# A change to a kernel

A Trainium2 kernel in raw Bass. Each change is traced through the code before it is run; then its result is given, and at the end why.

## The kernel

This version passes the check below. Parts that the changes do not touch are left out, as marked.

~~~python
from contextlib import ExitStack
import concourse.bass as bass
from concourse import mybir
ALU = mybir.AluOpType
ACT = mybir.ActivationFunctionType
F32 = mybir.dt.float32
F32R = mybir.dt.float32r
BF16 = mybir.dt.bfloat16
AX_X = mybir.AxisListType.X
P = 128
B, S, H = 8, 512, 512
NH, HD = 16, 32
KC = H // P
QB = S // P
HC = P // HD
NE, O = 8, 512
NT = B * S // P
NB = B * KC
UNITS = QB * 2
LEAD = 2
AHEAD = 3
STACK = 3 * HD
SHIFT_ROWS = 2
# ... lines 24 to 28 left out
def build(nc, x, ctxT, wqT, wkvT, woT, routerT, router_b, expertT, expert_b, out):
    ctx = ExitStack()
    with ctx:
        def sem(name):
            return ctx.enter_context(nc.semaphore(name))
        size = {F32: 4, F32R: 4, BF16: 2}
        start = (nc.sbuf_base + 63) // 64 * 64
        class Place:
            def __init__(self, at):
                self.at = at
            def __call__(self, name, shape, dtype, at=None):
# ... lines 40 to 42 left out
                if at is None:
                    at = self.at
# ... lines 45 to 47 left out
        keep = Place(start)
        ident = keep("ident", [P, P], F32)
        c_all = keep("c_all", [P, NT, NE], F32)
# ... lines 51 to 56 stand in the diff
        eps = keep("eps", [P, 1], F32)
        zero = keep("zero", [P, 1], F32)
        turn = keep("turn", [P, 1], F32)
        att = Place(keep.at)
# ... lines 61 to 64 left out
        xt = att("xt", [P, QB, H], F32)
        xnT_h = att("xnT_h", [P, KC, S], F32R)
        xnT_l = att("xnT_l", [P, KC, S], F32R)
        ctx_raw = att("ctx_raw", [P, S], F32)
# ... lines 69 to 71 left out
        v_sb = att("v_sb", [P, QB, H], F32)
        qk = att("qk", [P, 4, S], F32R)
        QH, QL, KH, KL = range(4)
        qk_st = [att(f"qk_st{i}", [P, 2, HC, S], F32R) for i in range(KC)]
        pT_at = att.at
        pT = [att(f"pT{kb}", [P, HC, S - kb * P], F32) for kb in range(QB)]
        pT_end = att.at
# ... lines 79 to 94 stand in the diff
        wo_raw = raw("wo_raw", [P, KC, H], F32)
        ffn = Place(keep.at)
# ... lines 97 to 121 left out
        nbias = ffn("nbias", [P, 2], F32)
# ... lines 123 to 131 left out
        bias = Place(logits_at)
# ... lines 133 to 142 left out
        x1 = nc.dram_tensor("x1", [NT * P, H], F32, kind="Internal").ap()
        pairs = [ctx.enter_context(nc.psum_tensor(f"pair{i}", [P, 2, 512], F32)) for i in range(2)]
# ... lines 145 to 154 stand in the diff
        best_ps = taken_ps[2]
# ... lines 156 to 164 stand in the diff
            y_mm acc y_out
        """.split()
        names += [f"raw{e}_in" for e in range(NE)]
        s = {n: sem(n) for n in names}
        def some(value):
            return not isinstance(value, int) or value > 0
        POOL_LO = 3
        COUNTS = NE
        SUMS = NE - 1
        FIRSTS = (NE - 1) * 3
        FIRST_GROUPS = ((1, 2), (3, 4), (5, 6), (7,))
        FIRST_DONE = (0, 6, 6, 12, 12, 18, 18, 21)
        def f32(ap):
            return ap.bitcast(F32)
        def three(pe, dst, lh, ll, rh, rl, start, stop):
            pe.matmul(dst, lh, rh, start=start, stop=False)
            pe.matmul(dst, lh, rl, start=False, stop=False)
            return pe.matmul(dst, ll, rh, start=False, stop=stop)
        def target(c, v):
            k = v + LEAD
# ... lines 185 to 214 stand in the diff
            body(0, True, True, True)
            with eng.Fori(1, B - 2) as b:
                body(b, False, True, True)
            body(B - 2, False, True, False)
            body(B - 1, False, False, False)
            epilogue()
        block = ctx.enter_context(nc.Block())
        @block.sync
        def _(sp):
            sp.dma_start(xt[:], x[0:S, :].rearrange("(i p) h -> p i h", p=P)).then_inc(s["x_in"], 16)
            sp.dma_start(ctx_raw[:], ctxT[0:P, :]).then_inc(s["ctx_in"], 16)
# ... lines 226 to 264 stand in the diff
                        for e in range(early):
                            sp.dma_start(w_raw[:, e], r_v[:, e]).then_inc(s[f"raw{e}_in"], 16)
            def load_block(t, i, name):
                if some(t * 16):
# ... lines 269 to 276 stand in the diff
                sp.dma_start(bias_raw[0:NE, :], router_b).then_inc(s["bias_in"], 16)
                for e in range(early, NE):
                    sp.dma_start(w_raw[:, e], r_v[:, e]).then_inc(s[f"raw{e}_in"], 16)
                load_block(1, 1, "xb_in")
                sp.wait_ge(s["bias_zero"], 1)
                for k in range(BIAS_PARTS):
# ... lines 283 to 298 stand in the diff
                        sp.wait_ge(s["hT_mm"], t + i + 1)
# ... lines 300 to 326 left out
        def _(pe):
            def freed(task, k):
                for name in {"Q": ("q_hi", "q_lo"), "K": ("k_hi", "k_lo"), "V": ("v_ok",),
                             "LNT": ("xT_hi", "xT_lo"), "WO": ("x1_ok",)}[task]:
                    pe.wait_ge(s[name], k + 1)
            def norm_turn(g, i, bank):
                pe.wait_ge(s["xn_ok"], g + 1)
                for k in range(KC):
                    mm = pe.transpose(j_ps[bank][:, k * P:(k + 1) * P], xt[:, i, k * P:(k + 1) * P], ident[:])
                mm.then_inc(s["xT_mm"], 1)
# ... lines 337 to 345 left out
            def keys(c, b, bank):
                if c == 0:
                    pe.wait_ge(s["ctx_split"], (b + 1) * 2)
                cols = slice(c * P, (c + 1) * P)
                three(pe, j_ps[bank][:], wkv_h[:, cols], wkv_l[:, cols], ctx_h[:], ctx_l[:], True, True)\
                    .then_inc(s["k_mm"], 1)
            def values(kb):
                rows = slice(kb * P, (kb + 1) * P)
# ... lines 354 to 368 stand in the diff
                u = n * UNITS + v
                i, pair = block_of(v), v % 2
# ... lines 371 to 391 stand in the diff
                w = S - kb * P
                if v == 0:
                    pe.wait_ge(s["rows_in"], (n + 1) * (16 * SHIFT_ROWS))
                if some(u):
                    pe.wait_ge(s["exps"], u)
                for j in range(2):
                    hh = 2 * pair + j
# ... lines 399 to 401 left out
            def values_of(n, c, b, kb):
                pe.wait_ge(s["causal"], n * UNITS + 2 * kb + 2)
                pe.wait_ge(s["v_ok"], b * QB + kb + 1)
                if kb == 0:
                    if some(n):
# ... lines 407 to 420 stand in the diff
                    freed("LNT", i - 2)
                norm_turn(i, i, i % 2)
            pe.wait_ge(s["w_hi"], 1)
            pe.wait_ge(s["w_lo"], 1)
# ... lines 425 to 436 left out
            pe.wait_ge(s["const_mask"], 3)
            for v in range(UNITS):
                scores(0, 0, v)
            turn_maxima(0, 0)
# ... lines 441 to 448 stand in the diff
            pe.wait_ge(s["w_hi"], 3)
# ... lines 450 to 502 stand in the diff
                pe.wait_ge(s[ok], t + 1)
# ... lines 504 to 589 left out
        def _(act):
# ... lines 591 to 593 left out
            def turned_tokens(g, i, bank):
                act.wait_ge(s["xT_mm"], g + 1)
                act.activation(xnT_h[:, :, i * P:(i + 1) * P], j_ps[bank][:].rearrange("p (k q) -> p k q", k=KC), ACT.Copy)\
                    .then_inc(s["xT_hi"], 1)
            def hi_of(n, part, name, bank):
                act.wait_ge(s[name + "_mm"], n + 1)
                if some(n * (16 * STACK_DMAS)):
                    act.wait_ge(s["stacked0"], n * (16 * STACK_DMAS))
# ... lines 602 to 618 stand in the diff
            for i in range(1, QB):
                turned_tokens(i, i, i % 2)
            hi_of(0, KH, "k", 0)
            hi_of(0, QH, "q", 1)
# ... lines 623 to 660 stand in the diff
                    if e == 1:
                        hi_block(0, 0, "hT_mm", "lg_mm", "hT_hi")
            def hi_block(t, i, mm, used, hi):
                act.wait_ge(s[mm], t + 1)
# ... lines 665 to 702 left out
            def normed(t, i):
                act.wait_ge(s["ln2_nb"], t - 1)
                act.activation(xb[i][:], xb[i][:], ACT.Identity, scale=rstd[:, i:i + 1], bias=nbias[:, i:i + 1])\
                    .then_inc(s["hn_ok"], 1)
# ... lines 707 to 767 left out
        def _(dve):
# ... lines 769 to 776 left out
            def normed(g, slot, src, dst, name, ok):
                dve.wait_ge(s[name + "_rs"], (g + 1) * 2)
                dve.tensor_scalar(dst, src, moments[:, slot, 0:1], rstd[:, slot:slot + 1], ALU.subtract, ALU.mult)\
                    .then_inc(s[ok], 1)
            def lo_weight(k, dst, src, hi):
                dve.wait_ge(s["w_hi"], k + 1)
                dve.tensor_tensor(dst[:], src[:], f32(hi[:]), ALU.subtract).then_inc(s["w_lo"], 1)
            def block_statistics(b, i):
                if i == 0:
                    dve.wait_ge(s["x_in"], (b + 1) * 16)
                statistics(b * QB + i, i, xt[:, i, :], "ln")
                mean_variance(b * QB + i, i, "ln")
            def norm_block(i):
                normed(i, i, xt[:, i, :], xt[:, i, :], "ln", "xn_ok")
            def turned_tokens(g, i, bank):
                dve.wait_ge(s["xT_hi"], g + 1)
                cols = slice(i * P, (i + 1) * P)
                dve.tensor_tensor(xnT_l[:, :, cols], j_ps[bank][:].rearrange("p (k q) -> p k q", k=KC),
                                  f32(xnT_h[:, :, cols]), ALU.subtract).then_inc(s["xT_lo"], 1)
            def lo_of(n, part, name, bank):
                dve.wait_ge(s[name + "_hi"], n + 1)
                full, hi = j_ps[bank], f32(qk[:, part - 1])
                if name == "q":
                    dve.scalar_tensor_tensor(qk[:, part], full[:], SCALE, hi, ALU.mult, ALU.subtract)\
                        .then_inc(s["q_lo"], 1)
                else:
                    dve.tensor_tensor(qk[:, part], full[:], hi, ALU.subtract).then_inc(s["k_lo"], 1)
            def maxima(n, c, v):
# ... lines 805 to 809 left out
                at = 2 * pair * QB + i
                dve.tensor_reduce(nmax[:, c % 2, at:at + QB + 1:QB], s_ps[:, :, 0:(i + 1) * P], AX_X, ALU.max, negate=True)\
                    .then_inc(s["negmax"], 1)
            def lo_shift(n):
                dve.wait_ge(s["nm_hi"], n + 1)
                if some(n * (16 * SHIFT_ROWS)):
# ... lines 816 to 834 stand in the diff
            norm_block(1)
# ... lines 836 to 849 left out
            lo_shift(0)
# ... lines 851 to 888 stand in the diff
                norm2(0, 0)
                residual(B - 1, 0, 0)
# ... lines 891 to 914 left out
            def split_bias():
# ... lines 916 to 922 left out
                dve.tensor_copy(bias_parts[rows, 1, :], bias_rest[rows, :]).then_inc(s["bias_split"], 1)
                dve.wait_ge(s["bias_split"], 2)
# ... lines 925 to 931 stand in the diff
                at = t * STEPS
# ... lines 933 to 1074 left out
                    dve.tensor_tensor(xb[i][:], b_ps[:], xb[i][:], ALU.add).then_inc(s["acc"], 1)
# ... lines 1076 to 1109 left out
        def _(pool):
# ... lines 1111 to 1130 left out
                pool.tensor_tensor(ctx_h[:], ctx_raw[:], zero[:].broadcast_to([P, S]), ALU.add).then_inc(s["ctx_split"], 1)
                pool.wait_ge(s["ctx_split"], b * 2 + 1)
                pool.tensor_tensor(ctx_l[:], ctx_raw[:], f32(ctx_h[:]), ALU.subtract).then_inc(s["ctx_split"], 1)
            def constants():
                pool.tensor_tensor(ident_r[:], ident[:], zero[:].broadcast_to([P, P]), ALU.add).then_inc(s["const_mask"], 1)
                pool.tensor_tensor(mask_r[:], mask_raw[:], zero[:].broadcast_to([P, P]), ALU.add).then_inc(s["const_mask"], 1)
                rows = slice(STACK, STACK + SHIFT_ROWS)
                pool.wait_ge(s["const_mask"], 3)
                for k, st in enumerate(qk_st):
# ... lines 1140 to 1153 stand in the diff
                    pool.wait_ge(s[NORMED[name]], g + 1 - SLOTS[name])
                r = rstd[:, slot:slot + 1]
# ... lines 1156 to 1184 stand in the diff
                diag = pT[kb][:, pair:pair + 2, 0:P]
# ... lines 1186 to 1205 stand in the diff
            deviation(0, 0, "ln2")
# ... lines 1207 to 1219 left out
            deviation(1, 1, "ln2")
            with pool.Fori(0, NT // 2 - 1) as pair:
# ... lines 1222 to 1228 stand in the diff
                pool.tensor_tensor(w_l[:, e], w_raw[:, e], f32(w_h[:, e]), ALU.subtract)\
                    .then_inc(s["ew_lo_pool"], 1)
# ... lines 1231 to 1273 left out
~~~

## The check

Each version is built for the chip and then run in the instruction-level simulator with its race detector on. The run must end, and the outputs must be finite and agree with the reference within bounds. A version can fail by a data race, a semaphore race, a deadlock, NaN or inf, wrong values, a read of memory that it has not written, or a refusal by the build. The simulator fills memory that was never written with NaN and refuses most reads of bytes that still belong to an earlier tile. The race detector takes semaphore waits and drains, with what follows from them, as order. Queue order serves between TensorE's matmuls and transposes, except in the row-tile case below; on another engine it does not order a compute instruction's write after an earlier compute instruction's read, whatever the distance. It also counts as data races, when nothing orders them, two engines on one PSUM bank and 32-partition quadrant, reads included; two matmuls from different row tiles of one tiling mode into one bank and quadrant; and two Pool instructions in which different Q7 cores both read or both write the same 16 partitions, the cores being counted from each operand's start partition. A wait on an engine's compute instruction covers its earlier compute instructions. Most reads of SBUF or PSUM bytes last written under another tensor's name are refused, padding included.

## Change 1, to the kernel above

~~~diff
--- before.py
+++ after.py
@@ -51,6 +51,7 @@
         stats = keep("stats", [P, QB, 6], F32)
         moments = keep("moments", [P, QB, 2], F32)
         rstd = keep("rstd", [P, QB], F32)
+        nmean = keep("nmean", [P, QB], F32)
         minus_one = keep("minus_one", [P, 1], F32)
         half = keep("half", [P, 1], F32)
         minus_half = keep("minus_half", [P, 1], F32)
@@ -79,16 +80,17 @@
         nmax = att("nmax", [P, 2, HC * QB], F32)
         nm_h = att("nm_h", [P, P], F32R)
         nm_l = att("nm_l", [P, P], F32R)
-        mask_raw = att("mask_raw", [P, P], F32)
         ident_r = att("ident_r", [P, P], F32R)
         mask_r = att("mask_r", [P, P], F32R)
         ones = att("ones", [P, HD], F32)
-        o_sb = att("o_sb", [P, S], F32)
+        acc = att("acc", [P, HC, S - P], F32)
+        mask_raw = att("mask_raw", [P, P], F32, at=att.at - 4 * HC * (S - P))
+        o_sb = [att(f"o_sb{i}", [P, S], F32) for i in range(3)]
         oT_h = att("oT_h", [P, KC, S], F32R)
         oT_l = att("oT_l", [P, KC, S], F32R)
         wo_h = att("wo_h", [P, KC, H], F32R)
         wo_l = att("wo_l", [P, KC, H], F32R)
-        xr = att("xr", [P, QB, H], F32)
+        xr = att("xr", [P, 2, H], F32)
         raw = Place(pT_at)
         wq_raw = raw("wq_raw", [P, KC, H], F32)
         wkv_raw = raw("wkv_raw", [P, 2 * H], F32)
@@ -145,10 +147,10 @@
         ps = [ctx.enter_context(nc.psum_tensor(f"ps{i}", [P, 512], F32)) for i in range(4, 8)]
         s_ps = pairs[0]
         e_ps = pairs[1]
-        r_ps = pairs[0][0:HC * QB, 0, S - P:S]
         j_ps = ps[2:4]
         o_ps = ps[0]
         d_ps = ps[1]
+        r_ps = d_ps[0:HC * QB, 0:P]
         l_ps = [pairs[i // 2][:, i % 2, :] for i in range(4)]
         h_ps = ps[0]
         taken_ps = [ps[1][:], ps[2][:], ps[3][:]]
@@ -156,9 +158,9 @@
         c_ps = ps[2]
         b_ps = ps[1]
         names = """
-            const_z const_one const_mask wkv_in wq_in wo_in w_hi w_lo x_in ctx_in ln_st ln_var ln_rs ln_centred xn_ok xT_mm xT_hi xT_lo ctx_split q_mm q_hi q_lo
-            k_mm k_hi k_lo stacked0 stacked1 st_ones v_mm v_ok scores negmax turned nm_hi nm_lo rows_in shifted exps causal pv
-            recips o_ok o_hi o_lo wo_mm x1_ok xr_in x1_out
+            const_z const_one const_mask wkv_in wq_in wo_in w_hi w_lo x_in ctx_in ln_st ln_var ln_rs ln_nm ln_nb xn_ok xT_mm xT_hi xT_lo ctx_split q_mm q_hi q_lo
+            k_mm k_hi k_lo stacked0 stacked1 st_ones v_mm v_ok scores negmax turned nm_hi nm_lo rows_in shifted exps causal added pv summed
+            recips o_ok o_hi o_lo wo_mm x1_ok xr_in0 xr_in1 x1_out0 x1_out1
             fw_hi fw_lo bias_in bias_zero bias_split bias_rest_ok bias_put sel_z sel_ok xb_in ln2_st ln2_var ln2_rs ln2_nm ln2_nb hn_ok
             hT_mm hT_hi hT_lo lg_mm lg_ok top best_ok gap_ok th_ok second_ok u_ok w2_ok count first_step c_sum c_half c_ok
             ew_hi ew_lo ew_lo_pool eb_in eb_hi eb_lo c_hi_ok xe_in ln3_st ln3_var ln3_rs en_ok eT_mm eT_hi eT_lo pad_z c_put cT_mm cT_ok cb_mm
@@ -185,30 +187,21 @@
             return 1 + k // UNITS, k % UNITS
         def block_of(v):
             return QB - 1 - v // 2
-        def fillers(c, v, first, last):
-            found = []
-            if v < KC and not (last and c > 0):
-                found.append(("Q", v))
-            if c == 0 and v < QB:
-                found.append(("V", v))
-            if v == 5 and not (last and c > 0):
-                found.append(("K", None))
-            if c == 1 and not first:
-                found.append(("WO", v))
-            return found
-        def openers(c, v, first, last):
-            found = []
-            if v == 1 and not (first and c == 0):
-                found.append(("PV", QB - 1))
-            if v == 6 and not (last and c == KC - 1):
-                found.append(("R", None))
-            if v in (4, 6, 7):
-                found.append(("PV", (4, 6, 7).index(v)))
-            if c == 0 and not last:
-                found += [("LNT", i) for i in {4: (0,), 6: (1,), 7: (2, 3)}.get(v, ())]
-            return found
-        def lnt_bank(i):
-            return 1 if i == QB - 1 else 0
+        TURN = 6
+        LAST = 7
+        QUERY = {0: 0, 2: 1, 3: 2, 4: 3}
+        KEY = 5
+        VALUE = {0: 0, 2: 1, 3: 2, 4: 3}
+        SUMMED = 1
+        TURNED = {6: (0, 1), 7: (2, 3)}
+        OUT_BUF = (0, 1, 2, 0)
+        DIVIDED = {1: (0, 176), 2: (176, 352), 3: (352, 512)}
+        SPLIT = {(0, 6): -1, (3, 0): 0, (3, 1): 1, (3, 6): 2}
+        ADDS = 2 * (QB - 1)
+        def key_bank(c):
+            return 1 if c in (1, 2) else 0
+        def out_block(c, v):
+            return 2 * (c - 1) + v // QB, v % QB
         SLOTS = {"ln": QB, "ln2": 2, "ln3": 2}
         NORMED = {"ln": "xn_ok", "ln2": "hn_ok", "ln3": "en_ok"}
         def over_batches(eng, body, epilogue):
@@ -226,39 +219,64 @@
             sp.dma_start(wkv_raw[:], wkvT).then_inc(s["wkv_in"], 16)
             sp.dma_start(wq_raw[:], wqT.rearrange("(c p) n -> p c n", p=P)).then_inc(s["wq_in"], 16)
             sp.dma_start(wo_raw[:], woT.rearrange("(c p) n -> p c n", p=P)).then_inc(s["wo_in"], 16)
-            def stack(n, c, stored=0):
+            def rows(n, c):
+                sp.wait_ge(s["nm_hi"], n + 1)
+                sp.wait_ge(s["nm_lo"], n + 1)
+                for k, part in enumerate((nm_h, nm_l)):
+                    row = slice(STACK + k, STACK + k + 1)
+                    sp.dma_start(f32(qk_st[c][row, 0].rearrange("p h (i q) -> p (h i) q", q=P)),
+                                 f32(part[0:HC * QB, :])).then_inc(s["rows_in"], 16)
+            def stack(n, c):
                 sp.wait_ge(s["k_hi"], n + 1)
                 sp.wait_ge(s["k_lo"], n + 1)
                 sp.wait_ge(s["q_hi"], n + 1)
                 sp.wait_ge(s["q_lo"], n + 1)
                 for pair in range(2):
-                    if pair == 1 and some(stored):
-                        sp.wait_ge(s["x1_out"], stored)
                     for g, (q, k) in enumerate(((QH, KH), (QL, KH), (QH, KL))):
                         for hh in (2 * pair, 2 * pair + 1):
                             sp.dma_start(f32(qk_st[c][g * HD:(g + 1) * HD, :, hh]),
                                          f32(qk[hh * HD:(hh + 1) * HD, q:k + 1:k - q]))\
                                 .then_inc(s[f"stacked{pair}"], 16)
             def tokens(ap, b):
-                return ap[bass.ds(b * S, S), :].rearrange("(i p) h -> p i h", p=P)
+                return ap[b * S:(b + 1) * S, :].rearrange("(i p) h -> p i h", p=P)
             def load_x(b):
                 sp.wait_ge(s["xT_mm"], b * QB)
                 sp.dma_start(xt[:], tokens(x, b)).then_inc(s["x_in"], 16)
+            def block(ap, b, i):
+                return ap[b * S + i * P:b * S + (i + 1) * P, :]
+            def load_residual(b, i):
+                before = (b * QB + i) // 2
+                if before:
+                    sp.wait_ge(s[f"x1_out{i % 2}"], before * 16)
+                sp.dma_start(xr[:, i % 2, :], block(x, b, i)).then_inc(s[f"xr_in{i % 2}"], 16)
+            def store_sum(b, i):
+                sp.wait_ge(s["x1_ok"], b * QB + i + 1)
+                sp.dma_start(block(x1, b, i), xr[:, i % 2, :]).then_inc(s[f"x1_out{i % 2}"], 16)
             def body(b, first, more, further):
                 for c in range(KC):
                     n = b * KC + c
                     if c == 0 and more:
                         sp.wait_ge(s["ctx_split"], (b + 1) * 2)
-                        sp.dma_start(ctx_raw[:], ctxT[bass.ds((b + 1) * P, P), :]).then_inc(s["ctx_in"], 16)
-                    if c == 0 and not first:
-                        sp.dma_start(xr[:], tokens(x, b - 1)).then_inc(s["xr_in"], 16)
-                    if c == 1 and further:
+                        sp.dma_start(ctx_raw[:], ctxT[(b + 1) * P:(b + 2) * P, :]).then_inc(s["ctx_in"], 16)
+                    if not first:
+                        if c == 0:
+                            load_residual(b - 1, 0)
+                            load_residual(b - 1, 1)
+                        elif c == 1:
+                            store_sum(b - 1, 0)
+                            load_residual(b - 1, 2)
+                        elif c == 2:
+                            store_sum(b - 1, 1)
+                            load_residual(b - 1, 3)
+                            store_sum(b - 1, 2)
+                        else:
+                            store_sum(b - 1, 3)
+                    if more or c < KC - 1:
+                        rows(n + 1, (c + 1) % KC)
+                    if more or c == 0:
+                        stack(n + AHEAD, (c + AHEAD) % KC)
+                    if c == 0 and further:
                         load_x(b + 2)
-                    if c == 2 and not first:
-                        sp.wait_ge(s["x1_ok"], b * QB)
-                        sp.dma_start(tokens(x1, b - 1), xr[:]).then_inc(s["x1_out"], 16)
-                    if more or c == 0:
-                        stack(n + AHEAD, (c + AHEAD) % KC, b * 16 if c == 3 and not first else 0)
                     if not more and c == 1:
                         sp.wait_ge(s["q_mm"], NB)
                         sp.wait_ge(s["k_mm"], NB)
@@ -269,8 +287,8 @@
                     sp.wait_ge(s[name], t * 16)
                 sp.dma_start(xb[i][:], x1[bass.ds(t * P, P), :]).then_inc(s[name], 16)
             def epilogue():
-                sp.wait_ge(s["x1_out"], (B - 1) * 16)
-                sp.dma_start(xr[:], tokens(x, B - 1)).then_inc(s["xr_in"], 16)
+                load_residual(B - 1, 0)
+                load_residual(B - 1, 1)
                 sp.wait_ge(s["shifted"], NB * UNITS)
                 load_block(0, 0, "xb_in")
                 sp.wait_ge(s["pv"], NB * QB)
@@ -283,16 +301,22 @@
                     sp.wait_ge(s["bias_split"], k + 1)
                     sp.dma_start(bias_rows[k * NE:(k + 1) * NE, :], bias_parts[0:NE, k, :])\
                         .then_inc(s["bias_put"], 16)
-                sp.wait_ge(s["x1_ok"], B * QB)
-                sp.dma_start(tokens(x1, B - 1), xr[:]).then_inc(s["x1_out"], 16)
-                sp.wait_ge(s["x1_out"], B * 16)
+                for i in range(QB):
+                    store_sum(B - 1, i)
+                    if i < 2:
+                        load_residual(B - 1, i + 2)
+                for k in range(2):
+                    sp.wait_ge(s[f"x1_out{k}"], B * QB // 2 * 16)
             r_v = routerT.rearrange("(c p) e o -> p e c o", p=P)
             e_v = expertT.rearrange("(c p) e o -> p e c o", p=P)
             stack(0, 0)
             load_x(1)
             stack(1, 1)
+            rows(0, 0)
             stack(2, 2)
-            over_batches(sp, body, epilogue)
+            for b in range(B):
+                body(b, b == 0, b < B - 1, b < B - 2)
+            epilogue()
             def router_pair(t, more):
                 for i in range(2):
                     if more:
@@ -354,15 +378,13 @@
                 three(pe, j_ps[0][:], ctx_h[:, rows], ctx_l[:, rows], wkv_h[:, H:2 * H], wkv_l[:, H:2 * H],
                       True, True)\
                     .then_inc(s["v_mm"], 1)
-            def project_out(b, i, cs, bank):
+            def project_out(b, i, c, bank):
                 rows = slice(i * P, (i + 1) * P)
-                for c in cs:
-                    if i == 0 and c in (0, KC - 1):
-                        split = (b + 1) * KC - (c == 0)
-                        pe.wait_ge(s["o_hi"], split)
-                        pe.wait_ge(s["o_lo"], split)
-                    mm = three(pe, j_ps[bank][:], oT_h[:, c, rows], oT_l[:, c, rows], wo_h[:, c, :], wo_l[:, c, :],
-                               c == 0, c == KC - 1)
+                if i == 0:
+                    pe.wait_ge(s["o_hi"], b * KC + c + 1)
+                    pe.wait_ge(s["o_lo"], b * KC + c + 1)
+                mm = three(pe, j_ps[bank][:], oT_h[:, c, rows], oT_l[:, c, rows], wo_h[:, c, :], wo_l[:, c, :],
+                           c == 0, c == KC - 1)
                 if c == KC - 1:
                     mm.then_inc(s["wo_mm"], 1)
             def scores(n, c, v):
@@ -371,21 +393,20 @@
                 w = (i + 1) * P
                 if v < 2:
                     pe.wait_ge(s[f"stacked{pair}"], (n + 1) * (16 * STACK_DMAS))
-                if v == 0 and some(n):
-                    pe.wait_ge(s["nm_hi"], n)
-                    pe.wait_ge(s["nm_lo"], n)
                 if some(u):
                     pe.wait_ge(s["negmax"], u)
                 for j in range(2):
                     hh = 2 * pair + j
                     pe.matmul(s_ps[:, j, 0:w], qk_st[c][0:STACK, 0, hh, i * P:w], qk_st[c][0:STACK, 1, hh, 0:w],
                               start=True, stop=False)
+                for j in range(2):
                     mm = pe.matmul(s_ps[:, j, i * P:w], ident_r[:], mask_r[:], start=False, stop=True)
                 mm.then_inc(s["scores"], 1)
             def turn_maxima(n, c):
                 pe.wait_ge(s["negmax"], (n + 1) * UNITS)
-                pe.transpose(r_ps, nmax[:, c % 2, :], ident[:])\
-                    .then_inc(s["turned"], 1)
+                if some(n - 1):
+                    pe.wait_ge(s["o_ok"], n - 1)
+                pe.transpose(r_ps, nmax[:, c % 2, :], ident[:]).then_inc(s["turned"], 1)
             def shifted_scores(n, c, v):
                 u = n * UNITS + v
                 kb, pair = v // 2, v % 2
@@ -407,14 +428,29 @@
                         pe.wait_ge(s["o_ok"], n)
                 for hh in range(HC):
                     h = c * HC + hh
-                    pe.matmul(o_ps[hh * HD:(hh + 1) * HD, kb * P:S], v_sb[:, kb, h * HD:(h + 1) * HD],
-                              pT[kb][:, hh, :], start=(kb == 0), stop=(kb == QB - 1),
-                              tile_position=(0, hh * HD), skip_group_check=True)
+                    mm = pe.matmul(o_ps[hh * HD:(hh + 1) * HD, kb * P:S], v_sb[:, kb, h * HD:(h + 1) * HD],
+                                   pT[kb][:, hh, :], start=(kb == 0), stop=(kb == QB - 1),
+                                   tile_position=(0, hh * HD), skip_group_check=True)
+                if kb > 0:
+                    mm.then_inc(s["pv"], 1)
+            def first_sums(n, turned):
+                if turned:
+                    pe.wait_ge(s["nm_hi"], n + 2)
+                    pe.wait_ge(s["nm_lo"], n + 2)
                 for hh in range(HC):
-                    mm = pe.matmul(d_ps[hh * HD:(hh + 1) * HD, kb * P:S], ones[:], pT[kb][:, hh, :],
-                                   start=(kb == 0), stop=(kb == QB - 1), tile_position=(0, hh * HD),
-                                   skip_group_check=True)
+                    mm = pe.matmul(d_ps[hh * HD:(hh + 1) * HD, 0:P], ones[:], pT[0][:, hh, 0:P],
+                                   start=True, stop=True, tile_position=(0, hh * HD), skip_group_check=True)
                 mm.then_inc(s["pv"], 1)
+            def other_sums(n):
+                pe.wait_ge(s["added"], (n + 1) * ADDS)
+                for hh in range(HC):
+                    mm = pe.matmul(d_ps[hh * HD:(hh + 1) * HD, P:S], ones[:], acc[:, hh, :],
+                                   start=True, stop=True, tile_position=(0, hh * HD), skip_group_check=True)
+                mm.then_inc(s["summed"], 1)
+            def finish_group(n, c, b):
+                values_of(n, c, b, QB - 2)
+                values_of(n, c, b, QB - 1)
+                other_sums(n)
             pe.wait_ge(s["const_one"], 1)
             for i in range(QB):
                 if i >= 2:
@@ -441,8 +477,8 @@
             freed("Q", 1)
             for k in range(KC):
                 queries(2, 2, k)
-            freed("Q", 2)
-            keys(2, 0, 1)
+            freed("K", 1)
+            keys(2, 0, 0)
             for v in range(LEAD):
                 scores(1, 1, v)
             pe.wait_ge(s["st_ones"], KC)
@@ -450,53 +486,59 @@
             pe.wait_ge(s["w_lo"], 3)
             def body(b, first, more, further):
                 last = not more
-                held = [("K", 1) if first else None, ("K", b * KC + AHEAD - 1)]
+                held = [("K", b * KC + AHEAD - 1), ("Q", b * KC + AHEAD - 1)]
                 def take(bank, task, k):
-                    if held[bank] is not None:
-                        freed(*held[bank])
+                    freed(*held[bank])
                     held[bank] = (task, k)
                 for c in range(KC):
                     n = b * KC + c
+                    ahead = more or c == 0
+                    def project(v):
+                        i, chunk = out_block(c, v)
+                        if chunk == 0:
+                            take(0, "WO", (b - 1) * QB + i)
+                        project_out(b - 1, i, chunk, 0)
+                    def turn_tokens(i):
+                        take(i % 2, "LNT", (b + 1) * QB + i)
+                        norm_turn((b + 1) * QB + i, i, i % 2)
                     for v in range(UNITS):
-                        for task, k in openers(c, v, first, last):
-                            if task == "R":
-                                turn_maxima(n + 1, c + 1)
-                            elif task == "PV":
-                                if k == QB - 1:
-                                    values_of(n - 1, (c - 1) % KC, b if c else b - 1, k)
-                                else:
-                                    values_of(n, c, b, k)
-                            else:
-                                take(lnt_bank(k), "LNT", (b + 1) * QB + k)
-                                norm_turn((b + 1) * QB + k, k, lnt_bank(k))
+                        out = c in (1, 2) and not first
+                        if v == TURN and (more or c < KC - 1):
+                            turn_maxima(n + 1, c + 1)
                         shifted_scores(n, c, v)
+                        if c == 1 and v == 0 and out:
+                            project(v)
+                        if c == 0 and v in VALUE:
+                            take(0, "V", b * QB + VALUE[v])
+                            values(VALUE[v])
+                        if v in QUERY and ahead:
+                            if QUERY[v] == 0:
+                                take(1, "Q", n + AHEAD)
+                            queries(n + AHEAD, (c + AHEAD) % KC, QUERY[v])
+                        if v == SUMMED and not (first and c == 0):
+                            finish_group(n - 1, (c - 1) % KC, b if c else b - 1)
+                        if v == TURN:
+                            values_of(n, c, b, 0)
+                        if v == LAST:
+                            first_sums(n, more or c < KC - 1)
+                            values_of(n, c, b, 1)
+                        if c == 0 and more:
+                            for i in TURNED.get(v, ()):
+                                turn_tokens(i)
+                        if out and not (c == 1 and v == 0):
+                            project(v)
                         g, vv = target(c, v)
                         if more or c + g < KC:
                             scores(n + g, (c + g) % KC, vv)
-                        for task, k in fillers(c, v, first, last):
-                            if task == "Q":
-                                if k == 0:
-                                    take(1, "Q", n + AHEAD)
-                                queries(n + AHEAD, (c + AHEAD) % KC, k)
-                            elif task == "K":
-                                take(1, "K", n + AHEAD)
-                                keys((c + AHEAD) % KC, b if c == 0 else b + 1, 1)
-                            elif task == "V":
-                                take(0, "V", b * QB + k)
-                                values(k)
-                            else:
-                                i, part = k // 2, k % 2
-                                if part == 0:
-                                    take(0, "WO", (b - 1) * QB + i)
-                                project_out(b - 1, i, (2 * part, 2 * part + 1), 0)
-                        if c == 2 and v == 4 and held[0] is not None:
-                            freed(*held[0])
-                            held[0] = None
+                        if v == KEY and ahead:
+                            take(key_bank(c), "K", n + AHEAD)
+                            keys((c + AHEAD) % KC, b if c == 0 else b + 1, key_bank(c))
             def epilogue():
-                values_of(NB - 1, KC - 1, B - 1, QB - 1)
+                finish_group(NB - 1, KC - 1, B - 1)
                 for i in range(QB):
-                    freed(*(("WO", (B - 1) * QB - 1), ("K", NB - 1), ("WO", (B - 1) * QB), ("WO", (B - 1) * QB + 1))[i])
-                    project_out(B - 1, i, range(KC), i % 2)
+                    freed(*(("WO", (B - 1) * QB - 1), ("Q", NB - 1), ("WO", (B - 1) * QB), ("WO", (B - 1) * QB + 1))[i])
+                    for c in range(KC):
+                        project_out(B - 1, i, c, i % 2)
                     if i == 1:
                         turn_block(0, 0, xb[0], "hn_ok", "hT_mm", "hT_hi")
             def turn_block(t, i, src, ok, done, hi):
@@ -602,17 +644,20 @@
                     act.wait_ge(s["stacked1"], n * (16 * STACK_DMAS))
                 act.activation(qk[:, part], j_ps[bank][:], ACT.Copy, scale=SCALE if name == "q" else 1.0)\
                     .then_inc(s[name + "_hi"], 1)
-            def shift_rows(n, c):
+            def hi_shift(n):
                 act.wait_ge(s["turned"], n + 1)
                 if some(n * (16 * SHIFT_ROWS)):
                     act.wait_ge(s["rows_in"], n * (16 * SHIFT_ROWS))
-                rows = slice(0, HC * QB)
-                act.activation(nm_h[rows, :], r_ps, ACT.Copy).then_inc(s["nm_hi"], 1)
-                act.wait_ge(s["nm_hi"], n + 1)
-                act.wait_ge(s["nm_lo"], n + 1)
-                for k, part in enumerate((nm_h, nm_l)):
-                    row = slice(STACK + k, STACK + k + 1)
-                    act.dma_start(f32(qk_st[c][row, 0].rearrange("p h (i q) -> p (h i) q", q=P)), f32(part[rows, :])).then_inc(s["rows_in"], 16)
+                act.activation(nm_h[0:HC * QB, :], r_ps, ACT.Copy).then_inc(s["nm_hi"], 1)
+            def hi_outputs(n, c, b):
+                act.wait_ge(s["o_ok"], n + 1)
+                if some(b * QB):
+                    act.wait_ge(s["wo_mm"], b * QB)
+                act.activation(oT_h[:, c, :], o_sb[OUT_BUF[c]][:], ACT.Copy).then_inc(s["o_hi"], 1)
+            def norm_tokens(g, i):
+                act.wait_ge(s["ln_nb"], g + 1 - QB)
+                act.activation(xt[:, i, :], xt[:, i, :], ACT.Identity, scale=rstd[:, i:i + 1], bias=nmean[:, i:i + 1])\
+                    .then_inc(s["xn_ok"], 1)
             hi_weight(wkv_h, wkv_raw, "wkv_in")
             turned_tokens(0, 0, 0)
             hi_weight(wq_h, wq_raw, "wq_in")
@@ -623,38 +668,50 @@
             hi_weight(wo_h, wo_raw, "wo_in")
             hi_of(1, KH, "k", 0)
             hi_of(1, QH, "q", 1)
-            shift_rows(0, 0)
+            hi_shift(0)
             hi_of(2, QH, "q", 1)
-            hi_of(2, KH, "k", 1)
+            hi_of(2, KH, "k", 0)
+            for i in range(QB):
+                norm_tokens(QB + i, i)
             act.wait_ge(s["w_lo"], 3)
             def body(b, first, more, further):
                 last = not more
                 for c in range(KC):
                     n = b * KC + c
+                    ahead = more or c == 0
                     for v in range(UNITS):
                         u = n * UNITS + v
                         kb, pair = v // 2, 2 * (v % 2)
-                        for task, a in openers(c, v, first, last):
-                            if task == "R":
-                                shift_rows(n + 1, (c + 1) % KC)
-                            elif task == "LNT":
-                                turned_tokens((b + 1) * QB + a, a, lnt_bank(a))
+                        if v == TURN and (more or c < KC - 1):
+                            hi_shift(n + 1)
                         act.wait_ge(s["shifted"], u + 1)
                         if some(n):
                             act.wait_ge(s["pv"], (n - 1) * QB + kb + 1)
+                            act.wait_ge(s["added"], (n - 1) * ADDS + max(v - 1, v % 2 + 1))
                         act.activation(pT[kb][:, pair:pair + 2, :], e_ps[:, :, 0:S - kb * P], ACT.Exp, bias=zero[:])\
                             .then_inc(s["exps"], 1)
-                        for task, a in fillers(c, v, first, last):
-                            if task == "Q" and a == KC - 1:
-                                hi_of(n + AHEAD, QH, "q", 1)
-                            elif task == "K":
-                                hi_of(n + AHEAD, KH, "k", 1)
-                            elif task == "V":
-                                act.wait_ge(s["v_mm"], b * QB + a + 1)
-                                if some(b):
-                                    act.wait_ge(s["pv"], (b * KC - 1) * QB + a + 1)
-                                act.activation(v_sb[:, a, :], j_ps[0][:], ACT.Copy).then_inc(s["v_ok"], 1)
+                        if c == 0 and v in VALUE:
+                            kv = VALUE[v]
+                            act.wait_ge(s["v_mm"], b * QB + kv + 1)
+                            if some(b):
+                                act.wait_ge(s["pv"], (b * KC - 1) * QB + kv + 1)
+                            act.activation(v_sb[:, kv, :], j_ps[0][:], ACT.Copy).then_inc(s["v_ok"], 1)
+                        if QUERY.get(v) == KC - 1 and ahead:
+                            hi_of(n + AHEAD, QH, "q", 1)
+                        if c == 0 and more:
+                            for i in TURNED.get(v, ()):
+                                turned_tokens((b + 1) * QB + i, i, i % 2)
+                        if v == KEY and ahead:
+                            hi_of(n + AHEAD, KH, "k", key_bank(c))
+                        if (c, v) in SPLIT and not (first and c == 0):
+                            d = SPLIT[c, v]
+                            hi_outputs(n - c + d, d % KC, b if d >= 0 else b - 1)
+                        if c == 2 and v in (1, 2, 3, 4) and further:
+                            norm_tokens((b + 2) * QB + v - 1, v - 1)
             def epilogue():
+                hi_outputs(NB - 1, KC - 1, B - 1)
+                act.wait_ge(s["x1_out0"], (B - 1) * QB // 2 * 16)
+                act.wait_ge(s["x1_out1"], (B - 1) * QB // 2 * 16)
                 for e in range(NE):
                     act.wait_ge(s[f"raw{e}_in"], 16)
                     act.activation(w_h[:, e], w_raw[:, e], ACT.Copy).then_inc(s["fw_hi"], 1)
@@ -816,19 +873,22 @@
                     dve.wait_ge(s["rows_in"], n * (16 * SHIFT_ROWS))
                 rows = slice(0, HC * QB)
                 dve.tensor_tensor(nm_l[rows, :], r_ps, f32(nm_h[rows, :]), ALU.subtract).then_inc(s["nm_lo"], 1)
-            def reciprocals(n):
-                dve.wait_ge(s["pv"], (n + 1) * QB)
-                if some(n):
-                    dve.wait_ge(s["o_lo"], n)
-                dve.reciprocal(o_sb[:], d_ps[:]).then_inc(s["recips"], 1)
-            def scaled(n):
-                dve.wait_ge(s["recips"], n + 1)
-                dve.tensor_tensor(o_sb[:], o_ps[:], o_sb[:], ALU.mult).then_inc(s["o_ok"], 1)
+            def reciprocals(n, c, v):
+                if v == SUMMED:
+                    dve.wait_ge(s["summed"], n + 1)
+                    before = n - (0, 3, 3, 2)[c]
+                    if some(before):
+                        dve.wait_ge(s["o_lo"], before)
+                cols = slice(*DIVIDED[v])
+                dve.reciprocal(o_sb[OUT_BUF[c]][:, cols], d_ps[:, cols]).then_inc(s["recips"], 1)
+            def scaled(n, c):
+                dve.wait_ge(s["recips"], (n + 1) * len(DIVIDED))
+                o = o_sb[OUT_BUF[c]]
+                dve.tensor_tensor(o[:], o_ps[:], o[:], ALU.mult).then_inc(s["o_ok"], 1)
             def residual(b, i, bank):
-                if i == 0:
-                    dve.wait_ge(s["xr_in"], (b + 1) * 16)
+                dve.wait_ge(s[f"xr_in{i % 2}"], (b * (QB // 2) + i // 2 + 1) * 16)
                 dve.wait_ge(s["wo_mm"], b * QB + i + 1)
-                dve.tensor_tensor(xr[:, i, :], j_ps[bank][:], xr[:, i, :], ALU.add).then_inc(s["x1_ok"], 1)
+                dve.tensor_tensor(xr[:, i % 2, :], j_ps[bank][:], xr[:, i % 2, :], ALU.add).then_inc(s["x1_ok"], 1)
             for i in range(QB):
                 block_statistics(0, i)
             norm_block(0)
@@ -851,38 +911,40 @@
             for i in range(QB):
                 block_statistics(1, i)
             lo_of(2, QL, "q", 1)
-            lo_of(2, KL, "k", 1)
+            lo_of(2, KL, "k", 0)
             for v in range(LEAD):
                 maxima(1, 1, v)
             def body(b, first, more, further):
                 last = not more
                 for c in range(KC):
                     n = b * KC + c
+                    ahead = more or c == 0
                     for v in range(UNITS):
-                        for task, a in openers(c, v, first, last):
-                            if task == "R":
-                                lo_shift(n + 1)
-                            elif task == "LNT":
-                                turned_tokens((b + 1) * QB + a, a, lnt_bank(a))
+                        if v == TURN and (more or c < KC - 1):
+                            lo_shift(n + 1)
+                        if c == 0 and more:
+                            for i in TURNED.get(v, ()):
+                                turned_tokens((b + 1) * QB + i, i, i % 2)
+                        if c in (1, 2) and not first and v % QB == QB - 1:
+                            residual(b - 1, out_block(c, v)[0], 0)
                         g, vv = target(c, v)
                         if more or c + g < KC:
                             maxima(n + g, (c + g) % KC, vv)
-                        if v == 1 and not (first and c == 0):
-                            reciprocals(n - 1)
-                        if v == 2 and not (first and c == 0):
-                            scaled(n - 1)
-                        for task, a in fillers(c, v, first, last):
-                            if task == "Q" and a == KC - 1:
-                                lo_of(n + AHEAD, QL, "q", 1)
-                            elif task == "K":
-                                lo_of(n + AHEAD, KL, "k", 1)
-                            elif task == "WO" and a % 2 == 1:
-                                residual(b - 1, a // 2, 0)
-                        if c == 2 and v % 2 == 1 and further:
-                            block_statistics(b + 2, v // 2)
+                        if not (first and c == 0):
+                            if v in DIVIDED:
+                                reciprocals(n - 1, (c - 1) % KC, v)
+                            if v == 4:
+                                scaled(n - 1, (c - 1) % KC)
+                        if QUERY.get(v) == KC - 1 and ahead:
+                            lo_of(n + AHEAD, QL, "q", 1)
+                        if v == KEY and ahead:
+                            lo_of(n + AHEAD, KL, "k", key_bank(c))
+                        if c == 1 and v >= QB and further:
+                            block_statistics(b + 2, v - QB)
             def epilogue():
-                reciprocals(NB - 1)
-                scaled(NB - 1)
+                for v in DIVIDED:
+                    reciprocals(NB - 1, KC - 1, v)
+                scaled(NB - 1, KC - 1)
                 dve.memset(bias_rows[:], 0.0).then_inc(s["bias_zero"], 1)
                 stats2(0, 0)
                 mean_variance(0, 0, "ln2")
@@ -925,7 +987,8 @@
                 dve.tensor_tensor(bias_parts[rows, 2, :], bias_rest[rows, :], bias_parts[rows, 1, :], ALU.subtract)\
                     .then_inc(s["bias_split"], 1)
             over_batches(dve, body, epilogue)
-            dve.wait_ge(s["x1_out"], B * 16)
+            for k in range(2):
+                dve.wait_ge(s[f"x1_out{k}"], B * QB // 2 * 16)
             STEPS = 6
             def top_two(t, i, best, taken, behind, ahead=False, between=lambda k: None):
                 lg = logits[i]
@@ -1140,14 +1203,10 @@
                     if some(k):
                         pool.wait_ge(s["st_ones"], k)
                     pool.memset(f32(st[rows, 1]), 1.0).then_inc(s["st_ones"], 1)
-            def split_outputs(n, c, b):
-                pool.wait_ge(s["o_ok"], n + 1)
-                if c == 0:
-                    if some(b * QB):
-                        pool.wait_ge(s["wo_mm"], b * QB)
-                pool.tensor_tensor(oT_h[:, c, :], o_sb[:], zero[:].broadcast_to([P, S]), ALU.add).then_inc(s["o_hi"], 1)
+            def lo_outputs(n, c):
                 pool.wait_ge(s["o_hi"], n + 1)
-                pool.tensor_tensor(oT_l[:, c, :], o_sb[:], f32(oT_h[:, c, :]), ALU.subtract).then_inc(s["o_lo"], 1)
+                pool.tensor_tensor(oT_l[:, c, :], o_sb[OUT_BUF[c]][:], f32(oT_h[:, c, :]), ALU.subtract)\
+                    .then_inc(s["o_lo"], 1)
             def deviation(g, slot, name):
                 pool.wait_ge(s[name + "_var"], g + 1)
                 if some(g + 1 - SLOTS[name]):
@@ -1156,29 +1215,36 @@
                 pool.tensor_tensor(r, moments[:, slot, 1:2], eps[:], ALU.add).then_inc(s[name + "_rs"], 1)
                 pool.wait_ge(s[name + "_rs"], g * 2 + 1)
                 pool.tensor_tensor(r, r, minus_half[:], ALU.pow).then_inc(s[name + "_rs"], 1)
-            def normed(g, slot, src, dst, name):
-                pool.wait_ge(s[name + "_rs"], (g + 1) * 2)
-                pool.tensor_tensor(dst, src, moments[:, slot, 0:1].broadcast_to([P, H]), ALU.subtract)\
-                    .then_inc(s[name + "_centred"], 1)
-                pool.wait_ge(s[name + "_centred"], g + 1 - QB)
-                pool.tensor_tensor(dst, dst, rstd[:, slot:slot + 1].broadcast_to([P, H]), ALU.mult)\
-                    .then_inc(s[NORMED[name]], 1)
-            def offset(t, i):
-                pool.wait_ge(s["ln2_rs"], (t + 1) * 2)
-                pool.tensor_tensor(nbias[:, i:i + 1], moments[:, i, 0:1], rstd[:, i:i + 1], ALU.mult)\
-                    .then_inc(s["ln2_nm"], 1)
-                pool.wait_ge(s["ln2_nm"], t - 1)
-                pool.tensor_tensor(nbias[:, i:i + 1], nbias[:, i:i + 1], minus_one[:], ALU.mult)\
-                    .then_inc(s["ln2_nb"], 1)
+            def offset(t, i, name, out):
+                pool.wait_ge(s[name + "_rs"], (t + 1) * 2)
+                pool.tensor_tensor(out[:, i:i + 1], moments[:, i, 0:1], rstd[:, i:i + 1], ALU.mult)\
+                    .then_inc(s[name + "_nm"], 1)
+                pool.wait_ge(s[name + "_nm"], t + 1 - SLOTS[name])
+                pool.tensor_tensor(out[:, i:i + 1], out[:, i:i + 1], minus_one[:], ALU.mult)\
+                    .then_inc(s[name + "_nb"], 1)
             split_context(0)
             for i in range(QB):
                 deviation(i, i, "ln")
             constants()
             pool.wait_ge(s["st_ones"], KC)
-            def norm_turned(b, i):
+            def scales(b, i):
                 g = b * QB + i
                 deviation(g, i, "ln")
-                normed(g, i, xt[:, i, :], xt[:, i, :], "ln")
+                offset(g, i, "ln", nmean)
+            def add(n, v):
+                kb, pair = v // 2, 2 * (v % 2)
+                at = n * ADDS + v - 2
+                heads = slice(pair, pair + 2)
+                if kb == 1:
+                    if some(n):
+                        pool.wait_ge(s["summed"], n)
+                    pool.tensor_tensor(acc[:, heads, :], pT[0][:, heads, P:S], pT[1][:, heads, :], ALU.add)\
+                        .then_inc(s["added"], 1)
+                else:
+                    pool.wait_ge(s["added"], at - 1)
+                    cols = slice((kb - 1) * P, S - P)
+                    pool.tensor_tensor(acc[:, heads, cols], acc[:, heads, cols], pT[kb][:, heads, :], ALU.add)\
+                        .then_inc(s["added"], 1)
             def hide_future(u, kb, v):
                 pool.wait_ge(s["exps"], u + 1)
                 pair = 2 * (v % 2)
@@ -1186,20 +1252,24 @@
                 pool.affine_select(out=diag, in_=diag, compare_op=ALU.is_ge, fill=0.0, base=0,
                                    pattern=[[0, 2], [1, P]], channel_multiplier=-1).then_inc(s["causal"], 1)
             for i in range(QB):
-                norm_turned(1, i)
+                scales(1, i)
             def body(b, first, more, further):
                 for c in range(KC):
                     n = b * KC + c
                     for v in range(UNITS):
                         hide_future(n * UNITS + v, v // 2, v)
+                        if v >= 2:
+                            pool.wait_ge(s["causal"], n * UNITS + v + 1)
+                            add(n, v)
                         if v == 0 and c == 1 and more:
                             split_context(b + 1)
-                        if v == (7 if c == 1 else 2) and not (first and c == 0):
-                            split_outputs(n - 1, (c - 1) % KC, b if c else b - 1)
-                        if further and (c, v) in ((2, 3), (2, 5), (2, 7), (3, 1)):
-                            norm_turned(b + 2, ((2, 3), (2, 5), (2, 7), (3, 1)).index((c, v)))
+                        if (c, v) in SPLIT and not (first and c == 0):
+                            d = SPLIT[c, v]
+                            lo_outputs(n - c + d, d % KC)
+                        if c == 1 and v >= QB and further:
+                            scales(b + 2, v - QB)
             def epilogue():
-                split_outputs(NB - 1, KC - 1, B - 1)
+                lo_outputs(NB - 1, KC - 1)
             for b in range(B):
                 body(b, b == 0, b < B - 1, b < B - 2)
             epilogue()
@@ -1222,7 +1292,7 @@
                 t = pair * 2
                 for i in range(2):
                     deviation(t + i + 2, i, "ln2")
-                    offset(t + i + 2, i)
+                    offset(t + i + 2, i, "ln2", nbias)
                     less_second(t + i, i)
             def lo_expert(e):
                 pool.wait_ge(s["ew_hi"], e + 1)
~~~

### Trace

1. Hunks in order.
- keep: adds `nmean` (16 B).
- att: adds `acc` (6144 B), puts `mask_raw` on `acc`'s first bytes, makes `o_sb` three buffers, cuts `xr` to two blocks.
- PSUM: `r_ps` moves from `pairs[0]` to `d_ps`.
- names: adds `ln_nm ln_nb added summed`, splits `xr_in` and `x1_out` in two.
- Schedule: tables replace `fillers`/`openers`.
- SP: `rows`, per-block residual loads and stores, batches unrolled.
- PE: `first_sums`, `other_sums`, `finish_group`, chunked `project_out`, new bank holders.
- ACT: `hi_shift`, `hi_outputs`, `norm_tokens`.
- DVE: reciprocals in three column pieces.
- Pool: `lo_outputs`, `scales`, `add`; `offset` generalised.

2. Space. att in bytes: xt and xnT 24576; ctx buffers, with two inferred for the unseen lines, 6144; wq/wkv splits, inferred, 24576; v_sb 8192; qk 8192; qk_st 65536; pT 20480; nmax, nm, ident_r, mask_r, ones 2304; acc 6144; o_sb 6144; oT 16384; wo 16384; xr 4096. This gives 209152. keep is about 1.7 to 2.3 KB, so about 211 KB against about 208 KiB. The base and alignment are not printed, so no overflow is shown.

3. `mask_raw` over `acc`. `constants()` reads it on Pool; the later `st_ones` wait on Pool covers that read. The first access to `acc` writes both halves, `acc[:, heads, :]` at v=2 and v=3, before any read under that name.

4. `add`. n=0: v=2 gives added 1, v=3 gives 2; v=4 waits `at - 1` = 1, v=5 waits 2, v=6 waits 3, v=7 waits 4. Each is the same head pair's previous addition. Widths are 384, 256, 128, matching pT[1..3]. At n=5, v=2 waits `summed` 5, so `other_sums(4)` has read `acc`. The exps wait and the causal wait cover the inputs. All start at partition 0 in SBUF, legal for Pool.

5. Can ACT overwrite pT too soon? Group n waits `added` at `(n-1)*6 + max(v-1, v%2+1)`: v=0 gives 1 and v=1 gives 2 (pT[0] read by the adds at v=2, 3); v=7 gives 6. `pv` now counts first_sums, then kb 1, 2, 3; kb=0 needs 1, after both readers of pT[0] on PE. Both hold.

6. `d_ps` bank. At group n, v=6, `turn_maxima(n+1)` waits `o_ok` n, which follows the reciprocals of n-1. ACT reads `r_ps` after `turned`, DVE after `nm_hi`; `first_sums(n, True)` waits `nm_hi` and `nm_lo` n+2. `other_sums` comes at the next v=1 with start=True on other columns: the Trainium skill's PSUM page says such a start clears written bits, not data, so columns 0:128 survive. In the last group no turn runs, but `values_of(...,0)` waits `o_ok` n before `first_sums`. For turn 1 there is no `o_ok` wait; its `negmax` wait covers DVE's `lo_shift(0)`. No conflict.

7. Removed `nm_hi`/`nm_lo` waits in `scores`: they protected `r_ps` inside `s_ps`, which no longer lives there. The mask matmuls still follow each bank's start.

8. `o_sb`. `reciprocals` waits o_lo `n - (0,3,3,2)[c]`: c=0, n=4 needs 4 (group 3, buffer 0); c=1, n=5 needs 2 (group 1); c=2, n=6 needs 3; c=3, n=7 needs 5 (group 4, buffer 0). SPLIT order is groups 4b-1, 4b, 4b+1, 4b+2, so o_hi/o_lo counts are n+1. `scaled` waits 3 recips per group. Correct.

9. `j_ps` banks. Start of batch: K(4b+2) in bank 0, Q(4b+2) in bank 1. c=0: V x4 then K in 0, Q in 1, LNT 0/2 in 0 and 1/3 in 1. c=1: WO in 0, Q then K in 1; c=2 alike; c=3: Q in 1, K in 0. The end matches the next `held`. Last batch: K(NB-1) in 0 frees at WO; Q(NB-1) remains in 1, as the epilogue states.

10. Does the in-order SP queue block itself? Batch b: c=0 loads residuals 0, 1, then rows (v=6), stack (k at v=5), then `load_x` (xT_mm at v=7). c=1: store 0 needs the residual at v=3, then rows at v=6. c=2: stores 1 and 2 are ready by v=3. c=3: store 3. stack(n+3) is needed by scores only from group n+1, v=6. DVE statistics at c=1, v=4 need x_in, issued before store 0. No cycle in the body.

11. Residual counts. `before` for b=1: 2, 2, 3, 3, matching earlier stores of each parity; totals are 16 per parity, `B*QB//2*16` = 256. x1 tiles 0 and 1 are loaded after 14 stores of each parity are complete.

12. LayerNorm move. xn_ok 1..4 come from DVE, 5 onward from ACT, which depends on ln_nb, ln_var, x_in 32 and xT_mm 4, so on all four. `deviation` waits xn_ok g-3, and the ACT reader of rstd and nmean increments it. `offset` for ln2 gives t-1 as before.

13. Epilogue. SP stores block 0, and so loads residual 2, only after the `bias_split` waits. Would DVE call `split_bias` after residual 2? That call is in lines left out; if it comes earlier there is no cycle.

14. SP's wait on `pv` NB*QB comes before the last `added` wait, so loads after it are not ordered after Pool's last read of pT[3]. Whether `bias_raw`, `w_raw` or `xb[1]` lies over pT is left out. ACT's `hi_outputs` waits o_ok, which follows `summed` and all additions, so `w_h` is ordered.

15. Weighing. The printed body closes everywhere; the riskiest new access is `r_ps` in `d_ps`, closed by the `nm_hi`/`nm_lo` n+2 waits. Steps 13 and 14 leave a possible deadlock or race on unseen lines, and step 2 a thin space margin. No fault follows from the printed lines, so the forecast is a pass.

Verdict before the run: it passes the check (chance of passing: 63 in 100).

### Result

The version passed the check.

## Why change 1 passed

A near version failed with a semaphore race:

~~~text
SemaphoreRace: SP (I-939) waits for semaphore $150 x1_out >= 432, which can be met by SP (I-931) (incremented it to 432) and also by SP (I-937) (incremented it to 448): on hardware the wait may pass after either.
~~~

From that version to this one (the hunks that bear on the fault; 4 others are left out):

~~~diff
--- before.py
+++ after.py
@@ -161,5 +161,5 @@
             const_z const_one const_mask wkv_in wq_in wo_in w_hi w_lo x_in ctx_in ln_st ln_var ln_rs ln_nm ln_nb xn_ok xT_mm xT_hi xT_lo ctx_split q_mm q_hi q_lo
             k_mm k_hi k_lo stacked0 stacked1 st_ones v_mm v_ok scores negmax turned nm_hi nm_lo rows_in shifted exps causal added pv summed
-            recips o_ok o_hi o_lo wo_mm x1_ok xr_in x1_out
+            recips o_ok o_hi o_lo wo_mm x1_ok xr_in0 xr_in1 x1_out0 x1_out1
             fw_hi fw_lo bias_in bias_zero bias_split bias_rest_ok bias_put sel_z sel_ok xb_in ln2_st ln2_var ln2_rs ln2_nm ln2_nb hn_ok
             hT_mm hT_hi hT_lo lg_mm lg_ok top best_ok gap_ok th_ok second_ok u_ok w2_ok count first_step c_sum c_half c_ok
@@ -246,10 +246,11 @@
                 return ap[b * S + i * P:b * S + (i + 1) * P, :]
             def load_residual(b, i):
-                if b * QB + i >= 2:
-                    sp.wait_ge(s["x1_out"], (b * QB + i - 1) * 16)
-                sp.dma_start(xr[:, i % 2, :], block(x, b, i)).then_inc(s["xr_in"], 16)
+                before = (b * QB + i) // 2
+                if before:
+                    sp.wait_ge(s[f"x1_out{i % 2}"], before * 16)
+                sp.dma_start(xr[:, i % 2, :], block(x, b, i)).then_inc(s[f"xr_in{i % 2}"], 16)
             def store_sum(b, i):
                 sp.wait_ge(s["x1_ok"], b * QB + i + 1)
-                sp.dma_start(block(x1, b, i), xr[:, i % 2, :]).then_inc(s["x1_out"], 16)
+                sp.dma_start(block(x1, b, i), xr[:, i % 2, :]).then_inc(s[f"x1_out{i % 2}"], 16)
             def body(b, first, more, further):
                 for c in range(KC):
~~~

The easiest place to break is the store-to-load hand-over of the two `xr` blocks. The load in `load_residual` must be ordered after the store's reads of the same half.

The near version counted all stores on one `x1_out` and waited `(b * QB + i - 1) * 16`. For block 28 (b=7, i=0) that is 27*16 = 432, yet 28 stores had been issued. Likely I-931 is `store_sum(6, 2)` and I-937 `store_sum(6, 3)`; increments to 432 and 448 could both meet I-939. The message gives the rule. The Trainium skill's DMA page gives the chip's ground: engines finish independently, so two DMAs in flight sharing a semaphore can fill each other's count.

Here the wait is `sp.wait_ge(s[f"x1_out{i % 2}"], before * 16)`. For block 28, `before` is 14, so 224: every even store issued so far. The next even store waits on `x1_ok`, which follows this load through `xr_in0` and `residual`. One semaphore therefore never has two stores in flight, and the count has one meaning. `xr_in0` and `xr_in1` split the loads likewise. The message does not say why the same excess at earlier batches was not the one reported.

The trace in hindsight. The forecast was right. Step 11 came nearest to deciding it: its counts 2, 2, 3, 3, the 16 stores per parity and the total of 256 recount correctly. It did not ask whether two stores on one semaphore could be in flight, which is the real risk, and the last step named `r_ps` as riskiest instead.

Steps 4 to 9 also recount correctly.

Step 2 used inferred sizes, and steps 13 and 14 rested on left-out lines. The pass settles these doubts for the build and simulator: space suffices, the epilogue does not block, and the loads after the `pv` wait race with nothing that the check sees.

To carry over. When a change splits one DMA into several over alternating buffers, check at each wait that every increment it does not count is ordered after the wait or after the increments it counts; if one is ordered after neither, as with 28 stores issued against a wait for 27, give each buffer its own semaphore.
